# A change to a kernel

A Trainium2 kernel in raw Bass. Each change is traced through the code before it is run; then its result is given, and at the end why.

## The inputs

The reference program's inputs, by name, type and shape:

~~~text
x: float32 [16, 256, 256]
ctx_1024: float32 [16, 256, 256]
L0_xattn_igate_kernel: float32 [768, 8]
L0_xattn_igate_bias: float32 [8]
L0_xattn_fgate_kernel: float32 [768, 8]
L0_xattn_fgate_bias: float32 [8]
L0_xattn_outnorm_weight: float32 [8, 32]
L0_ffn_w12: float32 [8, 1024, 256]
L0_ffn_w3: float32 [8, 256, 512]
L0_ffn_gate_w: float32 [8, 256]
~~~

## The kernel

This version passes the check below. Parts that the changes do not touch are left out, as marked.

~~~python
from contextlib import ExitStack
import numpy as np
import concourse.bass as bass
from concourse import mybir
ALU = mybir.AluOpType
ACT = mybir.ActivationFunctionType
AX = mybir.AxisListType
F32 = mybir.dt.float32
F32R = mybir.dt.float32r
BF16 = mybir.dt.bfloat16
I32 = mybir.dt.int32
U32 = mybir.dt.uint32
P = 128
B, S, E = 16, 256, 256
NH, DH = 8, 32
NE, HID = 8, 512
TOPK = 2
NC = S // P
NK = E // P
HG = P // DH
NG = NH // HG
DV = DH + 1
N = B * S
NT = N // P
TILES = (N * TOPK + NE * (P - 1)) // P
ROWS = N + P
ROW = E + NE
KH = HID // P
NX = 4
NI = 4
KS = float(DH) ** -0.5
LN_EPS, HEAD_EPS, NORM_EPS = 1e-5, 1e-6, 1e-6
PARTS = 3
MASKED = -1e30
def wait(eng, sem, value):
    if isinstance(value, int) and value <= 0:
        return
    eng.wait_ge(sem, value)
class Steps:
    def __init__(self, eng, sem, base):
        self.eng, self.sem, self.base, self.n = eng, sem, base, 0
    def then(self, ins):
        ins.then_inc(self.sem, 1)
        self.n += 1
        self.eng.wait_ge(self.sem, self.base + self.n)
def build(nc, x, ctx, ctxv, ctxT, gkq, gkk, gkv, ibias, fbias, onw, w12T, w3T, gateT, ident, identb,
          maskT, trib, marks, iota, nums, out):
    qT_dram = nc.dram_tensor("qT_scratch", (B, P, NG, S), F32).ap()
    gate_dram = nc.dram_tensor("gate_scratch", (B, 2 * NH, S), F32).ap()
    negM_dram = nc.dram_tensor("negM_scratch", (PARTS, B * NH, S), BF16).ap()
    g_dram = nc.dram_tensor("g_scratch", (B, PARTS, NH, S), BF16).ap()
    table = nc.dram_tensor("token_table", (ROWS, ROW), F32).ap()
# ... lines 53 to 58 left out
    with ExitStack() as stack:
        def sb(name, shape, dt=F32, on=None):
            return (on or stack).enter_context(nc.sbuf_tensor(name, shape, dt))
        def sem(name):
            return stack.enter_context(nc.semaphore(name))
        bank = [stack.enter_context(nc.psum_tensor(f"bank{i}", [P, 512], F32)) for i in range(8)]
# ... lines 65 to 81 left out
        KT = [sb(f"kt{i}", [P, NG, S], on=early) for i in range(2)]
        KVB = [sb(f"kvb{i}", [P, NG, HG, DV], on=early) for i in range(2)]
        RM = [sb(f"rm{i}", [PARTS * (NH + 1), NH, S], BF16, on=early) for i in range(2)]
        LG = [sb(f"lg{i}", [PARTS * (NH + 1), S], BF16, on=early) for i in range(2)]
        QBD = [sb(f"qbd{i}", [P, NG, HG, S], on=early) for i in range(2)]
# ... lines 87 to 110 left out
        QTB = [sb(f"qtb{i}", [P, NG, P], on=m) for i in range(2)]
        KN = [sb(f"kn{i}", [P, E], on=m) for i in range(2)]
        AUG = [sb(f"aug{i}", [P, NC, NH, DV], on=m) for i in range(2)]
        VW = [sb(f"vw{i}", [P, NH, DV], on=m) for i in range(2)]
        D = [sb(f"d{i}", [P, HG * P], on=m) for i in range(2)]
        C = [sb(f"c{i}", [P, HG * P], on=m) for i in range(2)]
        X = [sb(f"x3_{i}", [P, NC, NH, DH], on=m) for i in range(2)]
        TOT = [sb(f"tot{i}", [P, NC * NH, DV], on=m) for i in range(2)]
# ... lines 119 to 132 left out
        SCN = NT * NE
        def rt(name, w, dt=F32):
            return sb(name, [P, w], dt, on=r)
# ... lines 136 to 144 left out
        OHP = [rt(f"ohp{i}", NI * P, BF16) for i in range(4)]
        OHJ = [rt(f"ohj{i}", NI * TILES) for i in range(4)]
        OHN = [rt(f"ohn{i}", NI * 2 * TILES, BF16) for i in range(4)]
# ... lines 148 to 150 left out
        XG = [sb(f"xg{i}", [P, ROW], on=f) for i in range(NX)]
        XH = [sb(f"xh{i}", [P, NK, P], F32R, on=f) for i in range(2)]
        XL = [sb(f"xl{i}", [P, NK, P], F32R, on=f) for i in range(2)]
        SG = [sb(f"sg{i}", [P, HID], on=f) for i in range(2)]
        HD = [sb(f"hd{i}", [P, HID], on=f) for i in range(2)]
        HTH = [sb(f"hth{i}", [P, KH, P], F32R, on=f) for i in range(2)]
        HTL = [sb(f"htl{i}", [P, KH, P], F32R, on=f) for i in range(2)]
        W3H = [sb(f"w3h{i}", [P, KH * E], F32R, on=f) for i in range(2)]
        W3L = [sb(f"w3l{i}", [P, KH * E], F32R, on=f) for i in range(2)]
        YS = [sb(f"ys{i}", [P, E], on=f) for i in range(2)]
        PC = [sb(f"pc{i}", [P, 1], on=f) for i in range(NX)]
        IXG = [sb(f"ixg{i}", [P, 1], U32, on=f) for i in range(NX)]
        IXS = [sb(f"ixs{i}", [P, 1], U32, on=f) for i in range(2)]
        f.close()
        def sems(*names):
            return tuple(sem(n) for n in names)
        def two(name):
            return [sem(f"{name}_{i}") for i in range(2)]
# ... lines 169 to 204 left out
        def gating(eng, step, peeled=4):
            for b in range(peeled):
                step(b, b % 4)
            with eng.Fori(peeled // 4, B // 4) as it:
                for x in range(4):
                    step(it * 4 + x, x)
            for b in range(B, B + 2):
                step(b, b % 4)
        def mixing(eng, step):
            for b in range(4):
                step(b, b % 2)
            with eng.Fori(2, B // 2) as it:
                step(it * 2, 0)
                step(it * 2 + 1, 1)
            for b in range(B, B + 3):
                step(b, b % 2)
        def has(b, back):
            return not isinstance(b, int) or 0 <= b - back < B
        def inversion(eng, step):
            steps = TOPK * NT // NI
            for m in range(4):
                step(m, m)
            with eng.Fori(1, steps // 4 - 1) as it:
                for i in range(4):
                    step(it * 4 + i, i)
            for m in range(steps - 4, steps):
                step(m, m % 4)
        def expert_tiles(eng, step):
            for j in range(NX):
                step(j, j)
            with eng.Fori(1, TILES // NX) as it:
                for x in range(NX):
                    step(it * NX + x, x)
            for x in range(NX):
                step(TILES // NX * NX + x, x)
        def stages(j):
            if not isinstance(j, int):
                return True, True, True
            return j < TILES, j + 1 < TILES, j >= 1
        N_CONST, N_LATE = 4, 13
        PIECES0, PIECES2 = (0, 2), tuple(range(4, B, 2))
        W0 = len(PIECES0)
        W1 = W0 + B
        W2 = W1 + len(PIECES2)
        IN0, IN1 = 16 * W0 // 2, 16 * (W0 + B // 2) // 2
        K1 = 2 * NC
        LOADS3 = 1 + HG + 2
        LOADSV = 3
        def loaded(b, i, n):
            return 16 * n * ((b - i) // 2 + 1) if isinstance(b, int) else (b - i) * (8 * n) + 16 * n
        def three_parts(eng, ops, src, k, counter):
            for q in range(PARTS):
                ops.tensor_copy(parts[:, k, q, :], src[:]).then_inc(counter, 1)
                if q + 1 < PARTS:
                    eng.wait_ge(counter, 2 * q + 1)
                    ops.tensor_tensor(rest[:, k, q, :], src[:], parts[:, k, q, :], ALU.subtract).then_inc(counter, 1)
                    eng.wait_ge(counter, 2 * q + 2)
                    src = rest[:, k, q, :]
# ... lines 263 to 268 left out
            for dst, src in ((gq, gkq), (gk, gkk), (gv, gkv)):
                sp.dma_start(dst[:], src.rearrange("p (k g) -> p k g", k=NK)).then_inc(consts_in, 16)
            def later_constants():
                for dst, src in ((ib, ibias), (fb, fbias), (id_b, identb), (mask4, maskT), (io, iota), (numbers, nums)):
                    sp.dma_start(dst[:], src).then_inc(late_consts, 16)
                sp.dma_start(gate_w[:], gateT.rearrange("p (k g) -> p k g", k=NK)).then_inc(late_consts, 16)
                sp.dma_start(tri[:], trib.rearrange("p (a q) -> p a q", a=2)).then_inc(late_consts, 16)
                sp.dma_start(onwb[:], onw.rearrange("p (h d) -> p h d", h=NH)).then_inc(late_consts, 16)
                for i in range(2):
                    sp.dma_start(LG[i][0:PARTS, :], marks[0:PARTS, 0:S]).then_inc(late_consts, 16)
                    sp.dma_start(RM[i][PARTS:PARTS * (NH + 1), :, :],
                                 marks[PARTS:PARTS * (NH + 1), :].rearrange("q (h s) -> q h s", h=NH)
                                 ).then_inc(late_consts, 16)
                sp.wait_ge(zero_rows, 1)
                sp.dma_start(table[N:ROWS, :], zrow[:]).then_inc(zero_out, 16)
                sp.dma_start(out[N:ROWS, :], zrow[:, 0:E]).then_inc(zero_out, 16)
            def stage1(b, x):
                old, o = b - 5, 1 - x % 2
                if has(b, 0) and (not isinstance(b, int) or b >= 2):
                    wait(sp, q_ready, b - 3)
                    sp.dma_start(X1[x][:], x_t[b]).then_inc(x1_in[x], 16)
                if has(b, 5):
                    sp.wait_ge(qT_ready, old + 1)
                    sp.dma_start(qT_dram[old], QT1[o][:]).then_inc(qT_out[o], 16)
                if has(b, 1):
                    y = (x + 3) % 4
                    wait(sp, gates_psum, b - 4)
                    sp.dma_start(CT1[y][:], ctxT_t[b - 1]).then_inc(ct1_in[y], 16)
                if isinstance(b, int) and b == 3:
                    later_constants()
                if has(b, 5):
                    sp.wait_ge(gates_ready, old + 1)
                    sp.dma_start(gate_dram[old], GS1[o][:]).then_inc(gate_out[o], 16)
            gating(sp, stage1, peeled=8)
            for b in range(B + 2, B + 5):
                stage1(b, b % 4)
            for i in range(2):
                sp.wait_ge(gate_out[i], 16 * (B // 2))
            for k, dst in enumerate((gi, gf)):
                sp.dma_start(dst[:], gate_dram[:, k * NH:(k + 1) * NH, :]).then_inc(pair_in, 16)
            def load_scores(b, i):
                sp.dma_start(KT[i][:], ctxT_t[b]).then_inc(in3[i], 16)
                for j in range(HG):
                    sp.dma_start(QBD[i][j * DH:(j + 1) * DH, :, j, :],
                                 qT_dram[b, j * DH:(j + 1) * DH]).then_inc(in3[i], 16)
            for i in range(2):
                sp.wait_ge(qT_out[i], 16 * (B // 2))
            sp.wait_ge(zeroed, 1)
            load_scores(0, 0)
            load_scores(1, 1)
            for q in range(PARTS):
                sp.wait_ge(g_parts, q + 1)
                sp.dma_start(g_dram[:, q], parts[:, 1, q, :]).then_inc(parts_out, 16)
            sp.wait_ge(m_parts, 2 * PARTS - 1)
            sp.dma_start(negM_dram.rearrange("a q s -> q a s"), parts[:, 0]).then_inc(parts_out, 16)
            sp.wait_ge(parts_out, 16 * (1 + PARTS))
            sp.wait_ge(zero_out, 32)
            sp.wait_ge(cols_ready, 1)
            def store(b, i):
                sp.wait_ge(x2n_ready, b + 1)
                sp.dma_start(out_t[b], X[i][:].rearrange("p c h d -> p c (h d)")).then_inc(x_out[i], 16)
                sp.dma_start(table_t[b], X2N[i][:]).then_inc(row_out[i], 16)
            def step(b, i):
                o = 1 - i
                if has(b, 0):
                    wait(sp, s_ready, 2 * NG * (b - 1))
                    sp.dma_start(LG[i][PARTS:, :], g_dram[b].rearrange("q h s -> (q h) s")).then_inc(in3[i], 16)
                    sp.dma_start(RM[i][0:PARTS, :, :],
                                 negM_dram[:, bass.ds(b * NH, NH), :]).then_inc(in3[i], 16)
                    if not isinstance(b, int) or b >= 2:
                        load_scores(b, i)
                if has(b, 2):
                    wait(sp, x_out[i], 8 * (b - 2 - i))
                    sp.dma_start(X[i][:].rearrange("p c h d -> p c (h d)"), x_t[b - 2]).then_inc(inx[i], 16)
                if has(b, 0):
                    wait(sp, inter_ready, b - 1)
                    sp.dma_start(AUG[i][:].rearrange("p c h d -> p c (h d)"), ctxv_t[b]).then_inc(inv3[i], 16)
                    sp.dma_start(KN[i][:], ctx_t[b, :, 0, :]).then_inc(inv3[i], 16)
                    sp.dma_start(QTB[i][:], qT_dram[b, :, :, P:S]).then_inc(inv3[i], 16)
                if has(b, 3):
                    store(b - 3, o)
            mixing(sp, step)
            for i in range(2):
                sp.wait_ge(x_out[i], 16 * (B // 2))
                sp.wait_ge(row_out[i], 16 * (B // 2))
            sp.wait_ge(score_ready, B)
            sp.wait_ge(w_lo, W2 + B)
            for e in range(NE):
                sp.dma_start(w3[:, e], w3T[:, e * KH * E:(e + 1) * KH * E].rearrange(
                    "p (k d) -> p k d", k=KH)).then_inc(w3_in, 16)
            sp.wait_ge(probs_ready, 1)
            sp.dma_start(table[0:N, E:ROW].rearrange("(t p) e -> p t e", p=P),
                         pw[:].rearrange("p (t e) -> p t e", e=NE)).then_inc(probs_out, 16)
            sp.wait_ge(w3_in, 16 * NE)
            sp.wait_ge(probs_out, 16)
        @block.scalar
        def _(act):
            def power(out_, log_, in_, column, counter, n, ready):
                nc.scalar.activation(log_, in_, ACT.Ln, bias=eps[:, column:column + 1]).then_inc(counter, 1)
                act.wait_ge(counter, n)
                nc.scalar.activation(out_, log_, ACT.Exp, scale=-0.5).then_inc(ready, 1)
            def high(piece, i, count, steps=1, arrived=wst_in):
                act.wait_ge(arrived[i], count)
                nc.scalar.copy(w12h[:].rearrange("p e k h -> p (e k h)")[:, bass.ds(piece * HID, HID)],
                               wst[i][:]).then_inc(w_hi, steps)
            def stage1(b, x):
                i, o = x % 2, 1 - x % 2
                if has(b, 0):
                    act.wait_ge(ln1_steps, K1 * (b + 1))
                    power(rs1[x][:], lnv1[x][:], mv1[x][:, :, 1], 0, ln1_log, b + 1, ln1_rstd)
                if has(b, 1):
                    a_ = b - 1
                    act.wait_ge(qT_psum, a_ + 1)
                    wait(act, gates_psum, a_ - 1)
                    wait(act, qT_out[o], 8 * (a_ - o))
                    nc.scalar.copy(QT1[o][:].rearrange("p k s -> p (k s)"), bank[o][:]).then_inc(qT_ready, 1)
                if has(b, 2):
                    a_ = b - 2
                    act.wait_ge(gates_psum, a_ + 1)
                    wait(act, gate_out[i], 8 * (a_ - i))
                    nc.scalar.copy(GS1[i][:], bank[2 + i][0:2 * NH, 0:S]).then_inc(gates_ready, 1)
                if x % 2 and has(b, 2):
                    old = (x - 2) % 4
                    high(b - 2, old // 2, IN0 + 4 * (b - 2 - old) + 16, steps=2)
            nc.scalar.preload_act_table_set("natural_log_exp_and_others")
            for n, piece in enumerate(PIECES0):
                high(piece, n, 16)
            act.wait_ge(eps_set, 1)
            gating(act, stage1)
            def load2(n):
                act.wait_ge(w_lo, W1 - 2 + 2 * n if n < 2 else W1 + n - 1)
                at = PIECES2[n] * HID
                act.dma_start(wst[n % 2][:], w12T[:, at:at + HID]).then_inc(wst2_in[n % 2], 16)
            def pieces2(lo, hi):
                for n in range(lo, hi):
                    high(PIECES2[n], n % 2, 16 * (n // 2 + 1), arrived=wst2_in)
                    if n + 2 < len(PIECES2):
                        load2(n + 2)
            load2(0)
            load2(1)
            pieces2(0, 2)
            act.wait_ge(pair_in, 32)
            nc.scalar.activation(fa[:], gf[:], ACT.Abs, bias=fb[:, 0:1]).then_inc(abs_ready, 1)
            act.wait_ge(abs_ready, 1)
            nc.scalar.activation(fe[:], fa[:], ACT.Exp, scale=-1.0).then_inc(pair_act, 1)
            act.wait_ge(pair_act, 1)
            nc.scalar.activation(fl[:], fe[:], ACT.Ln, bias=1.0).then_inc(log_ready, 1)
            for q in range(PARTS):
                act.wait_ge(g_rest, q + 1)
                src = g[:] if q == 0 else rest[:, 1, q - 1, :]
                nc.scalar.copy(parts[:, 1, q, :], src).then_inc(g_parts, 1)
            act.wait_ge(g_ready, 1)
            nc.scalar.activation(dcol[:, 0, :], g[:, 0:P], ACT.Exp, bias=negM[:, P - 1:P])
            nc.scalar.activation(dcol[:, 1, :], negM[:, P:S], ACT.Exp, bias=M[:, P - 1:P])
            nc.scalar.activation(dcol[:, 2:4, :].rearrange("p a s -> p (a s)"), mx[:], ACT.Exp,
                                 scale=-1.0).then_inc(dcol_ready, 1)
            pieces2(2, len(PIECES2))
            def step(b, i):
                o = 1 - i
                if has(b, 1):
                    act.wait_ge(pv_group, 2 * NG * (b - 1) + NG)
                    wait(act, x2_ready, b - 2)
                    nc.scalar.copy(TOT[o][:, 0:NH, :].rearrange("p h d -> p (h d)"),
                                   bank[4][:, 0:NH * DV]).then_inc(o0_taken, 1)
                def weights(n):
                    if has(b, 0):
                        k = b * 2 * NG + n
                        act.wait_ge(e_ready, k + 1)
                        wait(act, c_ready, k - 1)
                        nc.scalar.activation(D[n % 2][:], bank[n % 2][:], ACT.Exp).then_inc(d_ready, 1)
                weights(0)
                weights(1)
                if has(b, 0):
                    act.wait_ge(kv_psum, b + 1)
                    wait(act, inter_ready, b - 1)
                    for j in range(HG):
                        lo, hi = j * DH, (j + 1) * DH
                        kv = bank[6][lo:hi, 0:NG * HG * DV].rearrange("p (n j d) -> p n j d", n=NG, j=HG)
                        nc.scalar.mul(KVB[i][lo:hi, :, j, :], kv[:, :, j, :], KS).then_inc(kvb_ready, 1)
                weights(2)
                if has(b, 1):
                    act.wait_ge(cen_ready, b)
                    wait(act, row_out[o], 8 * (b - 1 - o))
                    wait(act, x2t_psum, b - 2)
                    nc.scalar.activation(X2N[o][:].rearrange("p c (h d) -> p (c h) d", h=NH),
                                         TOT[o][:, :, 0:DH], ACT.Square).then_inc(sq_ready, 1)
                if has(b, 3):
                    act.wait_ge(x2t_psum, b - 2)
                    wait(act, score_psum, b - 3)
                    nc.scalar.copy(X2T[:].rearrange("p k s -> p (k s)"), bank[7][:]).then_inc(x2t_ready, 1)
                weights(3)
                if has(b, 2):
                    act.wait_ge(late_steps, 2 * NC * (b - 1))
                    power(rs3[:], lnv3[:], mv3[:, :, 1], 0, var3_log, b - 1, rstd3)
                if has(b, 1):
                    act.wait_ge(z_ready, b)
                    power(zp[:], lnz[:], z2[:], 1, z_log, b, zpow_ready)
                if has(b, 0):
                    high(b + B, i, IN1 + 8 * (b - i) + 16)
            mixing(act, step)
            act.wait_ge(r_diff, 1)
            nc.scalar.activation(ex[:], first[:], ACT.Exp).then_inc(r_exp, 1)
            def expert(j, x):
                i, o = x % 2, 1 - x % 2
                up, ahead, down = stages(j)
                if up:
                    act.wait_ge(up_ready, 2 * j + 1)
                    wait(act, hd_ready, j - 1)
                    nc.scalar.activation(SG[i][:], bank[2 * i][:], ACT.Silu).then_inc(sg_ready, 1)
                if down:
                    act.wait_ge(ht_psum, j)
                    wait(act, y_psum, j - 2)
                    nc.scalar.copy(HTH[o][:].rearrange("p k s -> p (k s)"), bank[5][:]).then_inc(hth_ready, 1)
                if ahead:
                    act.wait_ge(xt_psum, j + 2)
                    wait(act, up_ready, 2 * j)
                    nc.scalar.copy(XH[o][:].rearrange("p k s -> p (k s)"), bank[4][:, 0:E]).then_inc(xh_ready, 1)
                if up:
                    e = act.value_load(etab[0:1, bass.ds(j, 1)], min_val=0, max_val=NE - 1)
                    wait(act, y_psum, j - 1)
                    nc.scalar.copy(W3H[i][:], w3[:, bass.ds(e, 1)].rearrange("p a k d -> p (a k d)")
                                   ).then_inc(w3h_ready, 1)
                if ahead:
                    weigh(j + 1, (x + 1) % NX)
            def weigh(j, x):
                act.wait_ge(xg_in[x], (16 // NX) * (j - x) + 16)
                wait(act, ys_ready, j - NX + 1)
                e = act.value_load(etab[0:1, bass.ds(j, 1)], min_val=0, max_val=NE - 1)
                nc.scalar.copy(PC[x][:], XG[x][:, bass.ds(e + E, 1)]).then_inc(pc_ready, 1)
            act.wait_ge(tables, 1)
            act.wait_ge(w3_in, 16 * NE)
            act.wait_ge(xt_psum, 1)
            nc.scalar.copy(XH[0][:].rearrange("p k s -> p (k s)"), bank[4][:, 0:E]).then_inc(xh_ready, 1)
            weigh(0, 0)
            expert_tiles(act, expert)
        @block.vector
        def _(dve):
            v = nc.vector
            v.memset(zeros[:], 0.0).then_inc(pair_dve, 1)
            v.memset(eps[:, 0:1], LN_EPS)
            v.memset(eps[:, 1:2], HEAD_EPS).then_inc(eps_set, 1)
            v.memset(zrow[:], 0.0).then_inc(zero_rows, 1)
            dve.wait_ge(consts_in, 16 * N_CONST)
            v.tensor_tensor(gc[:], gk[:], gv[:], ALU.add).then_inc(gc_ready, 1)
            def statistics(counter, b, rows_, st_, mv_):
                for c in range(NC):
                    v.bn_stats(st_[:, c, :], rows_[:, c]).then_inc(counter, 1)
                dve.wait_ge(counter, K1 * b + NC)
                dve.sem_inc(dve_carrier, 1)
                for c in range(NC):
                    v.bn_aggr(mv_[:, c, :], st_[:, c, :]).then_inc(counter, 1)
            def stage1(b, x):
                if has(b, 0):
                    dve.wait_ge(x1_in[x], 4 * (b - x) + 16)
                    statistics(ln1_steps, b, X1[x], st1[x], mv1[x])
                if has(b, 1):
                    a_, y, o = b - 1, (x - 1) % 4, 1 - x % 2
                    dve.wait_ge(ln1_rstd, a_ + 1)
                    wait(dve, qT_psum, a_ - 1)
                    for c in range(NC):
                        ins = v.tensor_scalar(Q1[o][:, c, :], X1[y][:, c, :], mv1[y][:, c, 0:1],
                                              rs1[y][:, c:c + 1], ALU.subtract, ALU.mult)
                    ins.then_inc(q_ready, 1)
            gating(dve, stage1)
            for i in range(2):
                v.memset(QBD[i][:], 0.0)
                ins = v.memset(KVB[i][:], 0.0)
            ins.then_inc(zeroed, 1)
            dve.wait_ge(late_consts, 16 * N_LATE)
            st = Steps(dve, pair_dve, 1)
            dve.wait_ge(pair_in, 32)
            dve.wait_ge(pair_dve, 1)
            st.then(v.tensor_scalar(fm[:], gf[:], fb[:, 0:1], 0.0, ALU.add, ALU.min))
            dve.wait_ge(log_ready, 1)
            st.then(v.tensor_tensor(lsg[:], fm[:], fl[:], ALU.subtract))
            st.then(v.tensor_tensor_scan(cs[:], lsg[:], zeros[:], 0.0, ALU.add, ALU.add))
            st.then(v.scalar_tensor_tensor(g[:], gi[:], ib[:, 0:1], cs[:], ALU.add, ALU.subtract))
            dve.sem_inc(g_there, 1)
            st.then(v.tensor_tensor_scan(M[:], g[:], g[:], -3.0e38, ALU.max, ALU.max))
            st.then(v.tensor_scalar(negM[:], M[:], -1.0, None, ALU.mult))
            v.tensor_tensor(mx[:], cs[:], M[:], ALU.add).then_inc(g_ready, 1)
            three_parts(dve, v, negM, 0, m_parts)
            dve.wait_ge(cols_psum, 1)
            v.tensor_copy(cols[:].rearrange("p a q -> p (a q)"), bank[0][:]).then_inc(cols_ready, 1)
            routing = Steps(dve, r_steps, 0)
            EARLY = NC * (B - 1)
            def te(t):
                return t[:].rearrange("p (t e) -> p t e", e=NE)
            def top2(lo, hi):
                cut = slice(lo, hi)
                io_e = io[:, 0:NE].unsqueeze(1).broadcast_to([P, hi - lo, NE])
                def over_e(t):
                    return t[:, cut].unsqueeze(2).broadcast_to([P, hi - lo, NE])
                def argmax(src, best, onehot):
                    routing.then(v.tensor_reduce(best[:, cut], src, AX.X, ALU.max))
                    routing.then(v.tensor_tensor(te(ta)[:, cut], src, over_e(best), ALU.is_equal))
                    routing.then(v.scalar_tensor_tensor(te(tb)[:, cut], te(ta)[:, cut], float(-NE), io_e,
                                                   ALU.mult, ALU.add))
                    routing.then(v.tensor_reduce(first[:, cut], te(tb)[:, cut], AX.X, ALU.min))
                    routing.then(v.tensor_tensor(te(onehot)[:, cut], te(tb)[:, cut], over_e(first), ALU.is_equal))
# ... lines 569 to 573 left out
            def heads(t):
                return t[:].unsqueeze(2).broadcast_to([P, NC * NH, DH])
# ... lines 576 to 581 left out
                def combine(n):
                    if main:
                        k = b * 2 * NG + n
                        dve.wait_ge(s_ready, k + 1)
                        dve.wait_ge(d_ready, k + 1)
                        wait(dve, pv_group, k - 1)
                        v.scalar_tensor_tensor(C[n % 2][:], bank[2 + n % 2][:], KS, D[n % 2][:],
                                               ALU.mult, ALU.mult).then_inc(c_ready, 1)
# ... lines 590 to 645 left out
                    assert st.n == K3, st.n
                if isinstance(b, int) and b == B + 2:
                    dve.wait_ge(score_ready, B - 1)
                    dve.wait_ge(inter_ready, B)
                    top2(0, EARLY)
                if has(b, 3):
                    dve.wait_ge(score_psum, b - 2)
                    v.tensor_copy(scores[:, bass.ds((b - 3) * NC, NC), :],
                                  bank[6][:, NH * DV:NH * DV + NC * NE].rearrange("p (c e) -> p c e", c=NC)
                                  ).then_inc(score_ready, 1)
            mixing(dve, step)
            st = routing
            def over_all(t):
                return t[:].unsqueeze(2).broadcast_to([P, NT, NE])
            def probabilities():
                v.tensor_tensor(first[:], m2[:], m1[:], ALU.subtract).then_inc(r_diff, 1)
                dve.wait_ge(r_exp, 1)
                st.then(v.tensor_scalar(den2[:], ex[:], 1.0, None, ALU.add))
                st.then(v.reciprocal(p1[:], den2[:]))
                st.then(v.tensor_tensor(p2[:], ex[:], p1[:], ALU.mult))
                st.then(v.tensor_tensor(te(ta), te(oh1), over_all(p1), ALU.mult))
                st.then(v.tensor_tensor(te(tb), te(oh2), over_all(p2), ALU.mult))
                v.tensor_tensor(pw[:], ta[:], tb[:], ALU.add).then_inc(probs_ready, 1)
            def tile_experts():
                st.then(v.tensor_tensor(later[:].rearrange("p (t e) -> p t e", e=NE - 1),
                                        io[:, 0:TILES].unsqueeze(2).broadcast_to([P, TILES, NE - 1]),
                                        base[:, 1:NE].unsqueeze(1).broadcast_to([P, TILES, NE - 1]), ALU.is_ge))
                st.then(v.tensor_reduce(count[:], later[:].rearrange("p (t e) -> p t e", e=NE - 1), AX.X, ALU.add))
                st.then(v.tensor_copy(etab[:], count[:]))
            v.memset(zer[:], 0.0)
            dve.wait_ge(score_ready, B)
            for i in range(2):
                dve.wait_ge(x_out[i], 16 * (B // 2))
                dve.wait_ge(row_out[i], 16 * (B // 2))
            top2(EARLY, NT)
            v.tensor_tensor(abf[:], oh1[:], oh2[:], ALU.add).then_inc(r_ones, 1)
            dve.wait_ge(r_counts, 1)
            rank = bank[0][:, 0:SCN]
            tot = bank[0][:, SCN:2 * SCN]
            for e in range(NE):
                ins = v.tensor_tensor_scan(te(cum)[:, :, e], tot.rearrange("p (t e) -> p t e", e=NE)[:, :, e], zer[:],
                                           0.0, ALU.add, ALU.add)
            st.then(ins)
            st.then(v.tensor_scalar(nei[:], te(cum)[:, NT - 1, :], float(P - 1), None, ALU.add))
            st.then(v.tensor_scalar(neb[:], nei[:], 7, None, ALU.arith_shift_right))
            st.then(v.tensor_copy(nef[:], neb[:]))
            st.then(v.memset(base[:, 0:1], 0.0))
            st.then(v.tensor_tensor_scan(base[:, 1:], nef[:], zer[:, 0:NE], 0.0, ALU.add, ALU.add))
            st.then(v.tensor_tensor(slotS[:], cum[:], tot, ALU.subtract))
            st.then(v.tensor_tensor(slotS[:], slotS[:], rank, ALU.add))
            st.then(v.scalar_tensor_tensor(te(slotS), base[:, 0:NE].unsqueeze(1).broadcast_to([P, NT, NE]), float(P),
                                           te(slotS), ALU.mult, ALU.add))
            for k, oh in enumerate((oh1, oh2)):
                st.then(v.tensor_tensor(ta[:], oh[:], slotS[:], ALU.mult))
                st.then(v.tensor_reduce(slot[:].rearrange("p (t k) -> p t k", k=TOPK)[:, :, k], te(ta), AX.X, ALU.add))
            st.then(v.tensor_copy(sloti[:], slot[:]))
            v.tensor_scalar(sj[:], sloti[:], 7, None, ALU.arith_shift_right)
            st.then(v.tensor_scalar(sp_[:], sloti[:], P - 1, None, ALU.bitwise_and))
            v.tensor_copy(jf[:], sj[:])
            st.then(v.tensor_copy(pf[:], sp_[:]))
            def hots(m, i):
                at = bass.ds(m * NI, NI)
                wait(dve, inverted, m - 3)
                v.tensor_tensor(OHP[i][:].rearrange("p (n q) -> p n q", n=NI),
                                io[:, 0:P].unsqueeze(1).broadcast_to([P, NI, P]),
                                pf[:, at].unsqueeze(2).broadcast_to([P, NI, P]), ALU.is_equal)
                v.tensor_tensor(OHJ[i][:].rearrange("p (n j) -> p n j", n=NI),
                                io[:, 0:TILES].unsqueeze(1).broadcast_to([P, NI, TILES]),
                                jf[:, at].unsqueeze(2).broadcast_to([P, NI, TILES]),
                                ALU.is_equal).then_inc(hots_made, 1)
                if isinstance(m, int) and m == TOPK * NT // NI - 4:
                    probabilities()
            inversion(dve, hots)
            tile_experts()
            dve.wait_ge(inverted, TOPK * NT // NI)
            st.then(v.tensor_scalar(fil[:], bank[1][:, TILES:2 * TILES], 0.0, io[:, P:P + 1], ALU.is_equal, ALU.mult))
            st.then(v.scalar_tensor_tensor(count[:], bank[1][:, TILES:2 * TILES], float(P), fil[:], ALU.mult, ALU.add))
            st.then(v.tensor_tensor(count[:], count[:], bank[1][:, 0:TILES], ALU.add))
            v.tensor_scalar(index[:], count[:], float(-P), None, ALU.add).then_inc(tables, 1)
            def low(j, i):
                dve.wait_ge(xh_ready, j + 1)
                wait(dve, up_ready, 2 * (j - 1))
                v.tensor_tensor(XL[i][:].rearrange("p k s -> p (k s)"), bank[4][:, 0:E],
                                XH[i][:].bitcast(F32).rearrange("p k s -> p (k s)"),
                                ALU.subtract).then_inc(xl_ready, 1)
            def expert(j, x):
                i, o = x % 2, 1 - x % 2
                up, ahead, down = stages(j)
                if down:
                    dve.wait_ge(hth_ready, j)
                    wait(dve, y_psum, j - 2)
                    v.tensor_tensor(HTL[o][:].rearrange("p k s -> p (k s)"), bank[5][:],
                                    HTH[o][:].bitcast(F32).rearrange("p k s -> p (k s)"),
                                    ALU.subtract).then_inc(htl_ready, 1)
                if up:
                    dve.wait_ge(sg_ready, j + 1)
                    dve.wait_ge(up_ready, 2 * (j + 1))
                    wait(dve, ht_psum, j - 1)
                    v.tensor_tensor(HD[i][:], SG[i][:], bank[2 * i + 1][:], ALU.mult).then_inc(hd_ready, 1)
                if ahead:
                    low(j + 1, 1 - i)
                if down:
                    dve.wait_ge(y_psum, j)
                    dve.wait_ge(pc_ready, j)
                    wait(dve, y_added, 16 * (j - 2))
                    v.tensor_scalar(YS[o][:], bank[6][:, 0:E], PC[(x - 1) % NX][:, 0:1], None, ALU.mult).then_inc(ys_ready, 1)
                if up:
                    e = dve.value_load(etab[0:1, bass.ds(j, 1)], min_val=0, max_val=NE - 1)
                    dve.wait_ge(w3h_ready, j + 1)
                    wait(dve, y_psum, j - 1)
                    v.tensor_tensor(W3L[i][:], w3[:, bass.ds(e, 1)].rearrange("p a k d -> p (a k d)"),
                                    W3H[i][:].bitcast(F32), ALU.subtract).then_inc(w3l_ready, 1)
            low(0, 0)
            dve.wait_ge(w3_in, 16 * NE)
            dve.wait_ge(tables, 1)
            expert_tiles(dve, expert)
        @block.gpsimd
        def _(pool):
            q = nc.gpsimd
            def low(piece, i, count, steps=1):
                pool.wait_ge(w_hi, count)
                at = bass.ds(piece * HID, HID)
                q.tensor_tensor(w12l[:].rearrange("p e k h -> p (e k h)")[:, at], wst[i][:],
                                w12h[:].bitcast(F32).rearrange("p e k h -> p (e k h)")[:, at],
                                ALU.subtract).then_inc(w_lo, steps)
            def load_w(piece, i, count):
                wait(pool, w_lo, count)
                pool.sem_inc(pool_carrier, 1)
                q.dma_start(wst[i][:], w12T[:, bass.ds(piece * HID, HID)]).then_inc(wst_in[i], 16)
            def stage1(b, x):
                if x % 2:
                    if has(b, 0):
                        load_w(b, x // 2, max(b - 1, 1) if isinstance(b, int) else b - 1)
                    if has(b, 2):
                        low(b - 2, (x - 2) % 4 // 2, W0 + b - 1, steps=2)
            for n, piece in enumerate(PIECES0):
                load_w(piece, n, 0)
            for n, piece in enumerate(PIECES0):
                low(piece, n, n + 1)
            gating(pool, stage1)
            for n in range(2):
                low(PIECES2[n], n % 2, W1 + n + 1)
            pool.wait_ge(g_there, 1)
            pool.sem_inc(g_rest, 1)
            for k in range(PARTS - 1):
                pool.wait_ge(g_parts, k + 1)
                src = g[:] if k == 0 else rest[:, 1, k - 1, :]
                q.tensor_tensor(rest[:, 1, k, :], src, parts[:, 1, k, :], ALU.subtract).then_inc(g_rest, 1)
            for n in range(2, len(PIECES2)):
                low(PIECES2[n], n % 2, W1 + n + 1)
            pool.wait_ge(cols_ready, 1)
            def step(b, i):
                pb, o = b - 2, 1 - i
                if has(b, 0):
                    pool.wait_ge(inv3[i], loaded(b, i, LOADSV))
                    wait(pool, inter_ready, b - 1)
                    q.tensor_tensor(VW[i][:], AUG[i][:, 0],
                                    cols[:, 0, bass.ds(b * NH, NH)].unsqueeze(2).broadcast_to([P, NH, DV]),
                                    ALU.mult).then_inc(vw_ready, 1)
                if has(b, 2) and not (isinstance(b, int) and b == B + 1):
                    parts_ = [TOT[i][:, c * NH:(c + 1) * NH, 0:DH] for c in range(NC)]
                    pool.wait_ge(sc_ready, pb + 1)
                    for c in range(NC):
                        ins = q.tensor_tensor(parts_[c], parts_[c], sc[:, c * NH:(c + 1) * NH].unsqueeze(2)
                                              .broadcast_to([P, NH, DH]), ALU.mult).then_inc(mix_steps, 1)
                    for c in range(NC):
                        pool.wait_ge(mix_steps, 2 * NC * pb + c + 1)
                        if c == NC - 1:
                            pool.sem_inc(y_done, 1)
                        q.tensor_tensor(parts_[c], parts_[c], onwb[:], ALU.mult).then_inc(mix_steps, 1)
                    pool.wait_ge(inx[i], 8 * (pb - i) + 16)
                    for c in range(NC):
                        pool.wait_ge(mix_steps, 2 * NC * pb + NC + c + 1)
                        ins = q.tensor_tensor(X[i][:, c], X[i][:, c], parts_[c], ALU.add)
                    ins.then_inc(x2_ready, 1)
                if has(b, 0):
                    load_w(b + B, i, W2 - 1 + b)
                if has(b, 1):
                    low(b - 1 + B, o, W2 + b)
            mixing(pool, step)
            def number(m, i):
                pool.wait_ge(hots_made, m + 1)
                wait(pool, inverted, m - 3)
                q.tensor_tensor(OHN[i][:].rearrange("p (n a j) -> p n a j", n=NI, a=2),
                                OHJ[i][:].rearrange("p (n j) -> p n j", n=NI).unsqueeze(2)
                                .broadcast_to([P, NI, 2, TILES]),
                                numbers[:, bass.ds(m * (2 * NI), 2 * NI)].rearrange("p (n a) -> p n a", a=2)
                                .unsqueeze(3).broadcast_to([P, NI, 2, TILES]), ALU.mult).then_inc(hots_ready, 1)
            inversion(pool, number)
            def gather(j, x):
                wait(pool, xt_psum, j - NX + 1)
                wait(pool, pc_ready, j - NX + 1)
                pool.sem_inc(pool_carrier, 1)
                q.tensor_copy(IXG[x][:], index[:, bass.ds(j, 1)]).then_inc(ixg_ready, 1)
                pool.wait_ge(ixg_ready, j + 1)
                pool.sem_inc(pool_carrier, 1)
                q.indirect_dma_start(out=XG[x][:], out_offset=None, in_=table,
                                     in_offset=bass.IndirectOffsetOnAxis(ap=IXG[x][:, 0:1], axis=0)
                                     ).then_inc(xg_in[x], 16)
            def add(j, i):
                wait(pool, y_added, 16 * j)
                pool.sem_inc(pool_carrier, 1)
                q.tensor_copy(IXS[i][:], index[:, bass.ds(j, 1)]).then_inc(ixs_ready, 1)
                pool.wait_ge(ixs_ready, j + 1)
                pool.wait_ge(ys_ready, j + 1)
                pool.sem_inc(pool_carrier, 1)
                q.indirect_dma_start(out=out, out_offset=bass.IndirectOffsetOnAxis(ap=IXS[i][:, 0:1], axis=0),
                                     in_=YS[i][:], in_offset=None, compute_op=ALU.add).then_inc(y_added, 16)
            def expert(j, x):
                if not isinstance(j, int) or j + NX - 1 < TILES:
                    gather(j + NX - 1, (x - 1) % NX)
                if stages(j)[2]:
                    add(j - 1, 1 - x % 2)
            pool.wait_ge(tables, 1)
            pool.wait_ge(probs_out, 16)
            for i in range(2):
                pool.wait_ge(x_out[i], 16 * (B // 2))
                pool.wait_ge(row_out[i], 16 * (B // 2))
            pool.wait_ge(zero_out, 32)
            for x in range(NX - 1):
                gather(x, x)
            expert_tiles(pool, expert)
            pool.wait_ge(y_added, 16 * TILES)
        @block.tensor
        def _(pe):
            mm = nc.tensor.matmul
            pe.wait_ge(consts_in, 16 * N_CONST)
            pe.wait_ge(gc_ready, 1)
            def turn(b, i):
                pe.wait_ge(q_ready, b + 1)
                wait(pe, qT_ready, b - 1)
                for k in range(NK):
                    for c in range(NC):
                        ins = nc.tensor.transpose(bank[i][:, k * S + c * P:k * S + (c + 1) * P],
                                                  Q1[i][:, c, k * P:(k + 1) * P], id_f[:])
                ins.then_inc(qT_psum, 1)
            def gates(b, x):
                pe.wait_ge(qT_ready, b + 1)
                pe.wait_ge(ct1_in[x], 4 * (b - x) + 16)
                wait(pe, gates_ready, b - 1)
                i = x % 2
                o = bank[2 + i][0:2 * NH, 0:S]
                for k in range(NK):
                    mm(o, gq[:, k, :], QT1[i][:, k, :], start=(k == 0), stop=False)
                for k in range(NK):
                    ins = mm(o, gc[:, k, :], CT1[x][:, k, :], start=False, stop=(k == NK - 1))
                ins.then_inc(gates_psum, 1)
            def stage1(b, x):
                if has(b, 1):
                    turn(b - 1, 1 - x % 2)
                if has(b, 2):
                    gates(b - 2, (x - 2) % 4)
            gating(pe, stage1)
            pe.wait_ge(dcol_ready, 1)
            for k in range(4):
                ins = nc.tensor.transpose(bank[0][:, k * P:(k + 1) * P], dcol[:, k, :], id_f[:])
            ins.then_inc(cols_psum, 1)
            pe.wait_ge(cols_ready, 1)
            pe.wait_ge(late_consts, 16 * N_LATE)
            def step(b, i):
                main, last, late, o = has(b, 0), has(b, 1), has(b, 3), 1 - i
                def exponents(n):
                    c, hg = n // NG, n % NG
                    k = b * 2 * NG + n
                    wait(pe, d_ready, k - 1)
                    mm(bank[n % 2][:], LG[i][:, c * P:(c + 1) * P],
                       RM[i][:, hg * HG:(hg + 1) * HG, c * P:(c + 1) * P], start=True, stop=False)
                    mm(bank[n % 2][:], id_b[:], mask4[:], start=False, stop=True).then_inc(e_ready, 1)
                    wait(pe, c_ready, k - 1)
                    mm(bank[2 + n % 2][:], KT[i][:, hg, c * P:(c + 1) * P],
                       QBD[i][:, hg, :, c * P:(c + 1) * P], start=True, stop=True).then_inc(s_ready, 1)
                def values(vb, vi, n):
                    c, hg = n // NG, n % NG
                    pe.wait_ge(c_ready, vb * 2 * NG + n + 1)
                    if n == 0:
                        pe.wait_ge(inv3[vi], loaded(vb, vi, LOADSV))
                        wait(pe, o0_taken, vb)
                    if n == NG:
                        wait(pe, o1_taken, vb)
                    for j in range(HG):
                        h = hg * HG + j
                        ins = mm(bank[4 + c][:, h * DV:(h + 1) * DV], C[n % 2][:, j * P:(j + 1) * P],
                                 AUG[vi][:, c, h, :], start=True, stop=True)
                    ins.then_inc(pv_group, 1)
                if main:
                    pe.wait_ge(in3[i], loaded(b, i, LOADS3))
                    exponents(0)
                if last:
                    values(b - 1, o, 2)
# ... lines 935 to 978 left out
            def invert(m, i):
                first, end = isinstance(m, int) and m == 0, isinstance(m, int) and m == TOPK * NT // NI - 1
                pe.wait_ge(hots_ready, m + 1)
                for k in range(NI):
                    ins = mm(bank[1][:, 0:2 * TILES], OHP[i][:, k * P:(k + 1) * P],
                             OHN[i][:, k * 2 * TILES:(k + 1) * 2 * TILES], start=first and k == 0, stop=end and k == NI - 1)
                ins.then_inc(inverted, 1)
            inversion(pe, invert)
            def rows(j, x):
                pe.wait_ge(xg_in[x], (16 // NX) * (j - x) + 16)
                wait(pe, xl_ready, j)
                for k in range(NK):
                    ins = nc.tensor.transpose(bank[4][:, k * P:(k + 1) * P], XG[x][:, k * P:(k + 1) * P], id_f[:])
                ins.then_inc(xt_psum, 1)
# ... lines 993 to 995 left out
                def half_up(half):
                    acc = bank[2 * i + half][:]
                    for k in range(NK):
                        wh = w12h[:, bass.ds(e, 1), k, half * HID:(half + 1) * HID].rearrange("p a h -> p (a h)")
                        wl = w12l[:, bass.ds(e, 1), k, half * HID:(half + 1) * HID].rearrange("p a h -> p (a h)")
                        mm(acc, XH[i][:, k, :], wl, start=(k == 0), stop=False)
                        mm(acc, XL[i][:, k, :], wh, start=False, stop=False)
                        ins = mm(acc, XH[i][:, k, :], wh, start=False, stop=(k == NK - 1))
                    ins.then_inc(up_ready, 1)
# ... lines 1005 to 1034 left out
_OUT = (ROWS, E)
def kernel(x, ctx_1024, L0_xattn_igate_kernel, L0_xattn_igate_bias, L0_xattn_fgate_kernel,
# ... lines 1037 to 1049 left out
    marks[PARTS:] = np.tile(np.repeat(np.eye(NH), S, axis=1), (PARTS, 1))
    ins = {
# ... lines 1052 to 1056 left out
        "ibias": np.tile(a["ib"], B)[:, None],
        "fbias": np.tile(a["fb"], B)[:, None],
# ... lines 1059 to 1064 left out
        "maskT": np.tile(np.where(p > q, MASKED, 0.0), (1, HG)).astype(bf),
# ... lines 1066 to 1073 left out
    for name, v in ins.items():
        arrays["in_" + name] = np.ascontiguousarray(v)
        args.append(nc.dram_tensor("in_" + name, v.shape, mybir.dt.from_np(v.dtype), kind="ExternalInput").ap())
    args.append(nc.dram_tensor("out_rows", _OUT, F32, kind="ExternalOutput").ap())
# ... lines 1078 to 1081 left out
~~~

## The check

Each version is built for the chip and then run in the instruction-level simulator with its race detector on. The run must end, and the outputs must be finite and agree with the reference within bounds. A version can fail by a data race, a semaphore race, a deadlock, NaN or inf, wrong values, a read of memory that it has not written, or a refusal by the build. The simulator fills memory that was never written with NaN and refuses most reads of bytes that still belong to an earlier tile.

## Change 1, to the kernel above

~~~diff
--- before.py
+++ after.py
@@ -406,7 +406,6 @@
                         load2(n + 2)
             load2(0)
             load2(1)
-            pieces2(0, 2)
             act.wait_ge(pair_in, 32)
             nc.scalar.activation(fa[:], gf[:], ACT.Abs, bias=fb[:, 0:1]).then_inc(abs_ready, 1)
             act.wait_ge(abs_ready, 1)
@@ -422,7 +421,7 @@
             nc.scalar.activation(dcol[:, 1, :], negM[:, P:S], ACT.Exp, bias=M[:, P - 1:P])
             nc.scalar.activation(dcol[:, 2:4, :].rearrange("p a s -> p (a s)"), mx[:], ACT.Exp,
                                  scale=-1.0).then_inc(dcol_ready, 1)
-            pieces2(2, len(PIECES2))
+            pieces2(0, len(PIECES2))
             def step(b, i):
                 o = 1 - i
                 if has(b, 1):
~~~

### Trace

1. The diff, hunk by hunk.
- Hunk 1 removes `pieces2(0, 2)` from ScalarE, just after `load2(0)` and `load2(1)`. It touches `w12h`, `wst[0..1]`, `wst2_in`, `w_hi`, `w_lo`.
- Hunk 2 turns `pieces2(2, len(PIECES2))` into `pieces2(0, len(PIECES2))`. The copies of pieces n = 0, 1 and `load2(2)`, `load2(3)` now come after the instruction that raises `dcol_ready`.

2. Constants. W0 = 2, W1 = 18, PIECES2 = (4, 6, 8, 10, 12, 14), W2 = 24.
- `w_hi` after gating: 2 from PIECES0, plus `steps=2` at b = 3, 5, ..., 17, which is 8 trips and 16. The total is 18 = W1.
- `w_lo` likewise reaches 2 + 16 = 18 once GpSimd ends its gating.
- These counts agree with the constants.

3. What the removed block held.
- n = 0: wait `wst2_in[0]` ≥ 16, copy, `w_hi` becomes 19. Then `load2(2)` waits for `w_lo` ≥ W1 + 2 − 1 = 19.
- n = 1: wait `wst2_in[1]` ≥ 16, `w_hi` becomes 20. Then `load2(3)` waits for `w_lo` ≥ 20.
- All these waits and increments move with the block. The totals stay the same: n = 0..5 bring `w_hi` to 24 = W2.

4. ScalarE's new order after gating.
- `load2(0)` needs `w_lo` ≥ 16 and `load2(1)` needs ≥ 18. GpSimd's gating supplies both, so they pass.
- Then `pair_in` ≥ 32, Abs, Exp, Ln, and `log_ready` becomes 1.
- Then `for q in range(PARTS): act.wait_ge(g_rest, q + 1)`. At q = 0 ScalarE stops until `g_rest` ≥ 1.
- At that point `w_hi` is 18. The only increment of `w_hi` in the printed lines is in `high`, on ScalarE, and the next call of `high` is in `pieces2(0, ...)`, behind this wait.

5. GpSimd's order after gating.
- `for n in range(2): low(PIECES2[n], n % 2, W1 + n + 1)`, and `low` opens with `pool.wait_ge(w_hi, count)`. For n = 0 the count is 19, for n = 1 it is 20.
- Only after those two calls come `pool.wait_ge(g_there, 1)` and `pool.sem_inc(g_rest, 1)`.
- The other increments of `g_rest` are `.then_inc(g_rest, 1)` in the loop over k = 0, 1, later still on GpSimd.

6. Can `g_rest` reach 1 while `w_hi` is 18?
- VectorE gets `log_ready`, forms `g` and runs `dve.sem_inc(g_there, 1)`, so `g_there` is met. That semaphore is not `g_rest`, and GpSimd never reaches the wait on it.
- GpSimd stands at `w_hi` ≥ 19. ScalarE stands at `g_rest` ≥ 1. Each increment lies in program order behind the other engine's wait.
- In the passing code `pieces2(0, 2)` raised `w_hi` to 20 before the `g_rest` loop, which released both `low` calls. That line is the one removed.
- Could gating overshoot to 19? The condition is `x % 2 and has(b, 2)`. b = 1 gives b − 2 = −1 and fails. The peeled b = 3 passes. The loop gives b = 5 to 15, six trips. The tail gives b = 17. Eight trips times 2 is 16, so the count stops at 18. The cycle holds whatever the timing.

7. The other engines follow.
- SP reaches `sp.wait_ge(g_parts, 1)`. `g_parts` is raised by the ScalarE copy behind the `g_rest` wait, so SP stops.
- TensorE stops at `pe.wait_ge(dcol_ready, 1)`.
- VectorE finishes `three_parts` and stops at `dve.wait_ge(cols_psum, 1)`, which TensorE would raise.

8. Is a race met before the stop?
- `load2(0)` overwrites `wst[0]` after `w_lo` ≥ 16. The last gating use of `wst[0]` is piece 13 at b = 15 (old = 1, index 0), whose `low` brings `w_lo` to 2 + 14 = 16. That `low` waited on `w_hi` ≥ 16, so ScalarE's read is complete too.
- `wst[1]` last held piece 15, released at `w_lo` = 18, matching `load2(1)`.
- The Abs activation now follows the `load2(1)` DMA issue directly. It reads `gf`, covered by `pair_in` ≥ 32, and `fb`, loaded under `late_consts`. ScalarE has no wait on `late_consts` itself. SP issues that load at b = 3 without waiting for it. The removed waits were on `wst2_in` and `w_lo`; GpSimd's waits up to then are `w_hi` and `w_lo` only, so they carried no `late_consts` order. The ordering of this read is unaltered by the change.

9. The moved copies use the same operands, engine and shapes, and no buffer is added, so the build has nothing new to refuse. Parts of `step` and `expert` are left out; those functions run after the point where both engines stop.

10. Weighing. The wait cycle of step 6, ScalarE on `g_rest` ≥ 1 and GpSimd on `w_hi` ≥ 19, occurs on every schedule, before the mixing phase. Step 8 found no new unordered access ahead of it. The run is expected to end in a deadlock.

Verdict before the run: it deadlocks (chance of passing: 2 in 100).

### Result

The version deadlocked.

~~~text
DeadlockException: Deadlock detected!
simulate(): machine quiescent with 23 timeline(s) still parked — deadlock:
  core 0 I-1691: parked on SemWait { wait: SyncWait { sync_type: semaphore, id: 139, ant_name: Some("cols_psum"), wait_mode: sem_ge_imm, wait_value: Some(1), wait_reg: None }, receive_overhead_ns: 7 }
  core 0 I-267: parked on SemWait { wait: SyncWait { sync_type: semaphore, id: 131, ant_name: Some("g_parts"), wait_mode: sem_ge_imm, wait_value: Some(1), wait_reg: None }, receive_overhead_ns: 0 }
  core 0 I-2831: parked on SemWait { wait: SyncWait { sync_type: semaphore, id: 145, ant_name: Some("w_hi"), wait_mode: sem_ge_imm, wait_value: Some(19), wait_reg: None }, receive_overhead_ns: 35 }
  core 0 I-3524: parked on SemWait { wait: SyncWait { sync_type: semaphore, id: 138, ant_name: Some("dcol_ready"), wait_mode: sem_ge_imm, wait_value: Some(1), wait_reg: None }, receive_overhead_ns: 29 }
[cut]
~~~

## Trying a fix

Step 6 found it: I-2831 is GpSimd parked on `w_hi` 19, before it can raise `g_rest`; `cols_psum`, `g_parts` and `dcol_ready` follow. The message is cut before ScalarE's entry. The repair must put GpSimd's two early `low` calls behind its `g_rest` loop, matching ScalarE's new order.

~~~diff
--- before.py
+++ after.py
@@ -783,6 +783,4 @@
                 low(piece, n, n + 1)
             gating(pool, stage1)
-            for n in range(2):
-                low(PIECES2[n], n % 2, W1 + n + 1)
             pool.wait_ge(g_there, 1)
             pool.sem_inc(g_rest, 1)
@@ -791,5 +789,5 @@
                 src = g[:] if k == 0 else rest[:, 1, k - 1, :]
                 q.tensor_tensor(rest[:, 1, k, :], src, parts[:, 1, k, :], ALU.subtract).then_inc(g_rest, 1)
-            for n in range(2, len(PIECES2)):
+            for n in range(len(PIECES2)):
                 low(PIECES2[n], n % 2, W1 + n + 1)
             pool.wait_ge(cols_ready, 1)
~~~

After gating, GpSimd raises `g_rest` on `g_there`, so ScalarE reaches `dcol_ready` and then its six pieces. `load2(0)` and `load2(1)` need only `w_lo` 16 and 18, and `load2(2)` needs 19, which `low` supplies after `w_hi` 19. Both counts still end at 24. The writes of `rest` move earlier, but `g_there` follows VectorE's wait on `pair_in`, after all gates are stored. The left-out allocations leave a small risk. Chance of passing: 93 in 100.

The patched version passed the check.

The run confirms that moving the two early `low` calls behind the `g_rest` loop ends the wait cycle and brings up no second fault; the patched version was not run on a chip. The patch cures the fault and keeps the whole change, with every wait and count in place. It gives up the place of pieces n = 0, 1 on GpSimd ahead of its `rest` subtractions. Putting `pieces2(0, 2)` back on ScalarE would also break the cycle, but it would undo the change.

## Why change 1 failed

The rule comes from the code: each engine takes its waits in program order, so two engines deadlock when each has its increment behind a wait that only the other's blocked increment can satisfy. Before the change, `pieces2(0, 2)` ahead of ScalarE's `g_rest` loop matched GpSimd's early `low` calls. A chip would hang too (not run): the Trainium skill, Debugging Trainium Hangs, names an unsatisfiable set of semaphore waits as a cause of hangs.

The trace in hindsight. The forecast of a deadlock was right, and steps 2, 5 and 6, which hold, decided it. The message confirms the count of step 6 and the three stops of step 7, and shows that no race or build refusal ended the run first (steps 8, 9). Step 8's remark that ScalarE reads `fb` without its own `late_consts` wait fits the patched version too, which raised no race. Step 7 names the engines from the code; the message gives instruction ids and semaphore names, but no engine. Step 9 set aside the left-out parts of `step` and `expert`; the verdict did not rest on them.

To carry over. When a producer block is moved later on one engine in raw Bass, list every wait it now stands behind and check whether any of those semaphores is raised, directly or through other engines, only after a wait for the moved block's count. If so, the waits form a cycle, and one way to break it is to move the consumer's matching block behind those increments, as here.
